# A change to a kernel

A Trainium2 kernel in raw Bass. Each change is traced through the code before it is run; then its result is given, and at the end why.

## The inputs

From the reference program:

~~~python
kernel_name = 'mk_gnn_resnorm_d1_gnn_r8_b0dc7f'
_drawn_inputs = setup_inputs
def setup_inputs(seed: int=0):
    np.random.seed(seed)
    _w = jnp.asarray
    def _rec_inputs():
        import jax
        import jax.numpy as jnp
        _gk = jax.random.key(seed)
        x = -0.000202 + 1 * jax.random.normal(jax.random.fold_in(_gk, 1), (12500, 64), jnp.float32)
        src = jax.random.randint(jax.random.fold_in(_gk, 2), (200000,), 0, 12500, jnp.int32)
        dst = jax.random.randint(jax.random.fold_in(_gk, 3), (200000,), 0, 12500, jnp.int32)
        _o = jnp.argsort(dst, stable=True)
        src = src[_o]
        dst = dst[_o]
        return (x, src, dst)
    x, src, dst = _rec_inputs()
    def _L0_gnn_setup():
        import jax, jax.numpy as jnp
        import numpy as np
        N_NODES = 12500
        N_EDGES = 150000
        HID = 64
        N_LAYERS = 3
        GAMMA = -0.45
        ZETA = 1.05
        key = jax.random.key(seed)
        ks = jax.random.split(key, 8)
        s = 0.05
        return {'features': jax.random.normal(ks[0], (N_NODES, HID), jnp.float32), 'nb_W': jax.random.normal(ks[1], (N_LAYERS, HID, HID), jnp.float32) * s, 'nb_b': jnp.zeros((N_LAYERS, HID), jnp.float32), 'self_W': jax.random.normal(ks[2], (N_LAYERS, HID, HID), jnp.float32) * s, 'self_b': jnp.zeros((N_LAYERS, HID), jnp.float32), 'att1_W': jax.random.normal(ks[3], (N_LAYERS, 2 * HID, HID), jnp.float32) * s, 'att1_b': jnp.zeros((N_LAYERS, HID), jnp.float32), 'att2_W': jax.random.normal(ks[4], (N_LAYERS, HID, 1), jnp.float32) * s, 'att2_b': jnp.zeros((N_LAYERS, 1), jnp.float32), 'row': jax.random.randint(ks[5], (N_EDGES,), 0, N_NODES, jnp.int32), 'col': jax.random.randint(ks[6], (N_EDGES,), 0, N_NODES, jnp.int32)}
    _L0_gnn_all = _L0_gnn_setup()
    _L0_gnn_in = {k: v for k, v in _L0_gnn_all.items() if k in ('nb_W', 'nb_b', 'self_W', 'self_b', 'att1_W', 'att1_b', 'att2_W', 'att2_b')}
    del _L0_gnn_all
    return {'x': x, 'src': src, 'dst': dst, 'L0_gnn_nb_W': _L0_gnn_in['nb_W'], 'L0_gnn_nb_b': _L0_gnn_in['nb_b'], 'L0_gnn_self_W': _L0_gnn_in['self_W'], 'L0_gnn_self_b': _L0_gnn_in['self_b'], 'L0_gnn_att1_W': _L0_gnn_in['att1_W'], 'L0_gnn_att1_b': _L0_gnn_in['att1_b'], 'L0_gnn_att2_W': _L0_gnn_in['att2_W'], 'L0_gnn_att2_b': _L0_gnn_in['att2_b']}
def setup_inputs(seed=0):
    import zlib
    import numpy as np
    out = dict(_drawn_inputs(seed))
    spreads = {'L0_gnn_nb_b': (0.0, 0.8),
     'L0_gnn_self_b': (0.0, 0.8),
     'L0_gnn_att1_b': (0.0, 0.8),
     'L0_gnn_att2_b': (0.0, 0.8)}
    factors = {'L0_gnn_nb_W': 8.0, 'L0_gnn_self_W': 8.0, 'L0_gnn_att1_W': 8.0, 'L0_gnn_att2_W': 8.0}
    for name, (base, spread) in spreads.items():
        noise = np.random.default_rng([zlib.crc32(name.encode()), seed]).standard_normal(out[name].shape)
        drawn = base * np.exp(spread * noise) if base else spread * noise
        out[name] = jnp.asarray(drawn.astype(out[name].dtype))
    for name, factor in factors.items():
        out[name] = (out[name] * factor).astype(out[name].dtype)
    return out
~~~

## The kernel

This version passes the check below. Parts that the changes do not touch are left out, as marked.

~~~python
import math
from contextlib import ExitStack
import concourse.bass as bass
from concourse import mybir
F32 = mybir.dt.float32
BF16 = mybir.dt.bfloat16
I32 = mybir.dt.int32
ALU = mybir.AluOpType
ACT = mybir.ActivationFunctionType
AX = mybir.AxisListType
ds = bass.ds
GAMMA, ZETA = -0.45, 1.05
PARTS = 128
def ceil_div(a, b):
    return -(-a // b)
class Steps:
    def __init__(self, sem, base=0):
        self.sem, self.base, self.n = sem, base, 0
    def mark(self, instruction):
        self.n += 1
        return instruction.then_inc(self.sem, 1)
    def wait(self, engine):
        engine.wait_ge(self.sem, self.base + self.n)
def build(nc, x, src, dst, nb_W, nb_b, self_W, self_b, att1_W, att1_b, att2_W, att2_b, out):
    NODES, HID = x.shape
    EDGES = src.shape[0]
    LAYERS = nb_W.shape[0]
    U = 8
    GRP = 4
    BLOCKS = ceil_div(NODES, PARTS)
    NODE_STEPS = ceil_div(BLOCKS, 2 * GRP)
    NB = NODE_STEPS * 2 * GRP
    FULL = NODES // PARTS
    LAST = NODES - FULL * PARTS
    EC = EDGES // PARTS
    EREST = EDGES - EC * PARTS
    SORT_STEPS = ceil_div(EC + (EREST > 0), 2 * U)
    ECP = SORT_STEPS * 2 * U
    EMPTY = ECP * PARTS - EDGES
    TILES = ceil_div(EDGES + BLOCKS * PARTS, 8 * U * PARTS) * 8 * U
    A_STEPS = TILES // (2 * U)
    QUADS = TILES // (4 * U)
    K_STEPS = 3 * QUADS
    B_BODIES = QUADS // 2
    AHEAD = 8 * U
    COL_GROUPS = ceil_div(TILES + AHEAD, PARTS)
    SLOTS = max(TILES, ceil_div(EDGES + (BLOCKS + 1) * PARTS + EMPTY, PARTS))
    NONE = BLOCKS + 1
    TABLE = NB * PARTS
    def look_step(b, i):
        return b * 8 + (4 * (i // 3) + i % 3)
    ctx = ExitStack()
    with ctx:
        def sb(name, shape, dt):
            return ctx.enter_context(nc.sbuf_tensor(name, shape, dt))
        def sem(name):
            return ctx.enter_context(nc.semaphore(name))
        def two(name):
            return [sem(f"{name}{h}") for h in range(2)]
        slot_table = nc.dram_tensor("slot_table", (PARTS * SLOTS, 2), I32, kind="Internal").ap()
        qx_table = nc.dram_tensor("qx_table", (TABLE, 2 * HID), F32, kind="Internal").ap()
        y_table = nc.dram_tensor("y_table", (TABLE, HID), F32, kind="Internal").ap()
        kept_x = nc.dram_tensor("kept_x", (3 * QUADS * PARTS, U * HID), F32, kind="Internal").ap()
        col_rows = nc.dram_tensor("col_rows", (COL_GROUPS * PARTS, PARTS), BF16, kind="Internal").ap()
# ... lines 65 to 67 left out
        iota_f = sb("iota_f", [PARTS, PARTS], F32)
# ... lines 69 to 71 left out
        after = sb("after", [PARTS, PARTS], BF16)
        before_f = sb("before_f", [PARTS, PARTS], F32)
        ident_b = sb("ident_b", [PARTS, PARTS], BF16)
        ident_f = sb("ident_f", [PARTS, PARTS], F32)
        zeros_b = sb("zeros_b", [PARTS, 512], BF16)
        ones_f = sb("ones_f", [PARTS, 1], F32)
        real_b = sb("real_b", [PARTS, 1], BF16)
        real_t = sb("real_t", [PARTS, 1], F32)
        eps = sb("eps", [PARTS, 1], F32)
        x_cur = sb("x_cur", [PARTS, NB, HID], F32)
        total = sb("total", [PARTS, NB, HID], F32)
        acc = sb("acc", [PARTS, NB + U, HID], F32)
# ... lines 84 to 88 left out
        stat = sb("stat", [PARTS, 4, NB], F32)
# ... lines 90 to 99 left out
        bucket = p3[:, 8 * ECP:9 * ECP]
        acc_flat = acc[:, :, :].rearrange("p b d -> p (b d)")
        slots_in = acc_flat[:, 0:2 * SLOTS].bitcast(I32).rearrange("p (c w) -> p c w", w=2)
        started = acc_flat[:, 2 * SLOTS:2 * SLOTS + 256].bitcast(BF16)
        counts = acc_flat[:, 2 * SLOTS + 256:2 * SLOTS + 256 + PARTS]
        lane_hits = acc_flat[:, 2 * SLOTS + 384:2 * SLOTS + 384 + ECP // 2].bitcast(BF16)
        col_lo = p3[:, 0:COL_GROUPS * PARTS]
        col_turned = p3[:, COL_GROUPS * PARTS:2 * COL_GROUPS * PARTS].rearrange("p (i e) -> p i e", e=PARTS)
        col_tmp = x_cur[:, :, :].rearrange("p b d -> p (b d)")[:, 0:TILES].bitcast(I32)
# ... lines 109 to 120 left out
        def ring(name, shape, dt):
            return [sb(f"{name}{h}", shape, dt) for h in range(2)]
# ... lines 123 to 136 left out
        def in_p3(shape, dt):
            n = math.prod(shape) * (2 if dt == F32 else 1)
            flat = p3[:, taken[0]:taken[0] + n]
            taken[0] += n
            flat = flat.bitcast(F32) if dt == F32 else flat
            return flat.rearrange("p (k m) -> p k m", m=shape[1])
# ... lines 143 to 151 left out
        cnt = sb("cnt", [PARTS, 4], F32)
        cnt_i = sb("cnt_i", [PARTS, 2], I32)
        cnt_w = sb("cnt_w", [PARTS, PARTS], F32)
        bank = [ctx.enter_context(nc.psum_tensor(f"bank{i}", [PARTS, 512], F32)) for i in range(8)]
# ... lines 156 to 162 left out
        pool_go, pe_go, dve_go, sp_go = sem("pool_go"), sem("pe_go"), sem("dve_go"), sem("sp_go")
        s_iota, s_const, s_open, s_fillsrc, s_fill = (
            sem("s_iota"), sem("s_const"), sem("s_open"), sem("s_fillsrc"), sem("s_fill"))
        s_edges_in = sem("s_edges_in")
        s_chain, s_count = sem("s_chain"), sem("s_count")
        s_hist, s_tiles, s_starts, s_blk, s_blkuse = (
            sem("s_hist"), sem("s_tiles"), sem("s_starts"), sem("s_blk"), sem("s_blkuse"))
        s_pay, s_onehot, s_rank, s_pick, s_rest, s_idx, s_scat = (
            two("s_pay"), two("s_onehot"), two("s_rank"), two("s_pick"), two("s_rest"), two("s_idx"), two("s_scat"))
        s_slot = sem("s_slot")
        s_back, s_edges = sem("s_back"), sem("s_edges")
# ... lines 174 to 182 left out
        m_rows, m_ch, m_sqrt, m_d, m_y, m_yst = (
            sem("m_rows"), sem("m_ch"), sem("m_sqrt"), sem("m_d"), sem("m_y"), sem("m_yst"))
# ... lines 185 to 187 left out
            sem("k_onehot"), sem("k_rows"), sem("k_sel"), sem("k_wt"), sem("k_w"), sem("k_xs"), sem("g_xs"),
            two("k_acc"))
        l_end = sem("l_end")
        f_ch, f_sqrt, f_out, f_done = sem("f_ch"), sem("f_sqrt"), sem("f_out"), sem("f_done")
        ROW_LOADS = 16 * (1 + (EREST > 0))
        loads = [0]
        GOT = 16 * U
        def summed(l, b, i):
            c = i % 3
            return k_o[c], l * (QUADS + (c == 2)) + (b * 2 + (i // 3 + 1 + (c == 2)))
        def joined(l, b, i):
            h = i % 2
            return k_acc[h], l * (K_STEPS // 2 + h) + (b * 3 + (i // 2 + 1 + h))
        block = ctx.enter_context(nc.Block())
        @block.sync
        def _(sp):
            def load(to, of):
                loads[0] += 16
                sp.dma_start(to, of).then_inc(s_load, 16)
# ... lines 207 to 254 left out
                def load_columns(c, at):
                    sp.dma_start(k_cols[c], col_rows[ds(at, U), :].rearrange("t e -> (t e)")
                                 .partition_broadcast(PARTS).rearrange("p (t e) -> p t e", e=PARTS)).then_inc(k_colin[c], 16)
# ... lines 258 to 267 left out
                        sp.sem_inc(sp_go, 1)
                        sp.dma_start(k_x[i % 3][:, :, :], kept_x[ds((b * 6 + i) * PARTS, PARTS), :]
                                     .rearrange("p (k d) -> p k d", k=U)).then_inc(k_xin[i % 3], 16)
            sp.wait_ge(f_out, 1)
            sp.dma_start(out[0:FULL * PARTS, :].rearrange("(b p) d -> p b d", p=PARTS),
                         total[:, 0:FULL, :]).then_inc(f_done, 16)
            if LAST:
                sp.dma_start(out[FULL * PARTS:NODES, :], total[0:LAST, FULL, :]).then_inc(f_done, 16)
            sp.wait_ge(f_done, 16 * (1 + (LAST > 0)))
        @block.gpsimd
        def _(pool):
            pool.iota(iota_i[:, :], [[1, PARTS]], base=0, channel_multiplier=0).then_inc(s_iota, 1)
            pool.iota(part_i[:, :], [[0, 1]], base=0, channel_multiplier=1).then_inc(s_iota, 1)
            pool.wait_ge(s_fill, 16)
            with pool.Fori(0, SORT_STEPS) as g:
                for h in range(2):
                    pool.wait_ge(s_pay[h], g + 1)
                    pool.wait_ge(s_idx[h], g + 1)
                    pool.sem_inc(pool_go, 1)
                    for k in range(U):
                        pool.indirect_dma_start(
                            slot_table, bass.IndirectOffsetOnAxis(ap=index[h][:, k:k + 1], axis=0),
                            pay[h][:, k, :], None).then_inc(s_scat[h], 16)
            with pool.Fori(0, LAYERS) as l:
                pool.wait_ge(n_cur, l + 1)
                pool.sem_inc(pool_go, 1)
                with pool.Fori(0, NODE_STEPS) as b:
                    n = l * NODE_STEPS + b
                    for h in range(2):
                        pool.wait_ge(n_xt[h], n)
                        pool.sem_inc(pool_go, 1)
                        pool.tensor_copy(x_step[h][:, :, :],
                                         x_cur[:, ds((b * 2 + h) * GRP, GRP), :]).then_inc(n_x[h], 1)
                for h in range(2):
                    pool.wait_ge(n_qst[h], (l + 1) * (16 * NODE_STEPS))
                pool.wait_ge(n_xst, (l + 1) * 16)
                pool.sem_inc(pool_go, 1)
                with pool.Fori(0, QUADS) as b:
                    for j in range(4):
                        h = j % 2
                        g = l * A_STEPS + (b * 2 + j // 2)
                        pool.wait_ge(a_idx[h], l * (A_STEPS + 1) + (b * 2 + (j // 2 + 1)))
                        pool.wait_ge(a_add[h], g)
                        if j != 1:
                            pool.wait_ge(a_kept[h], (g if h == 0 else l * QUADS + b + 1) * 16)
                        pool.sem_inc(pool_go, 1)
                        for k in range(U):
                            pool.indirect_dma_start(
                                got[h][:, k, :], None, qx_table,
                                bass.IndirectOffsetOnAxis(ap=index[h][:, k:k + 1], axis=0)
                            ).then_inc(a_got[h], 16)
                for h in range(2):
                    pool.wait_ge(a_kept[h], (l + 1) * (16 * [2 * QUADS, QUADS][h]))
                pool.wait_ge(m_yst, (l + 1) * 16)
                pool.sem_inc(pool_go, 1)
                with pool.Fori(0, B_BODIES) as b:
                    for j in range(2):
                        pool.wait_ge(g_idx[j], l * (B_BODIES + 1) + b + 1)
                        pool.wait_ge(g_o[j], l * B_BODIES + b)
                        pool.sem_inc(pool_go, 1)
                        for k in range(U):
                            pool.indirect_dma_start(
                                got[j][:, k, 0:HID], None, y_table,
                                bass.IndirectOffsetOnAxis(ap=index[j][:, k:k + 1], axis=0)
                            ).then_inc(g_got[j], 16)
        @block.tensor
        def _(pe):
            mm = nc.tensor.matmul
            turn = nc.tensor.transpose
            def plus(to, lhsT, rhs):
                return mm(to, lhsT, rhs, start=False, stop=True, skip_group_check=True)
            pe.wait_ge(s_const, 1)
            pe.wait_ge(s_count, BLOCKS)
            mm(bank[5][:, 0:1], counts, ones_f[:, :], start=True, stop=True).then_inc(s_hist, 1)
            pe.wait_ge(s_tiles, 1)
            mm(bank[7][:, 0:1], before_f[:, :], cnt[:, 1:2], start=True, stop=True).then_inc(s_starts, 1)
            mm(bank_s[:, 0:PARTS], cnt_w[:, :], before_f[:, :], start=True, stop=True, skip_group_check=True)
            with pe.Fori(0, SORT_STEPS) as g:
                for h in range(2):
                    pe.wait_ge(s_onehot[h], g + 1)
                    for k in range(U):
                        plus(bank_s[:, 0:PARTS], upto[:, :], onehot[h][:, k, :]).then_inc(s_rank[h], 1)
                        pe.wait_ge(s_pick[h], g * U + (k + 1))
                        plus(bank_s[:, 0:PARTS], after[:, :], onehot[h][:, k, :]).then_inc(s_rest[h], 1)
# ... lines 352 to 411 left out
                def pick_rows(j, k):
                    pe.wait_ge(k_onehot, l * (K_STEPS + 2) + k + 1)
                    for q in range(2):
                        if not isinstance(k, int):
                            pe.wait_ge(k_sel, l * (2 * (K_STEPS + 1)) + (k - 2) * 2 + (q + 1))
                        for i in range(U // 2):
                            for s in range(3):
                                last = mm(bank_d[j][q][:, i, 0:NB], onehot_t[j][:, q * (U // 2) + i, :],
                                          d3[:, s, :], start=(s == 0), stop=(s == 2))
                        last.then_inc(k_rows, 1)
                def sum_edges(to, hot, rows, at, ready, half):
                    mm(to[:, :], zeros_b[:, 0:PARTS], zeros_b[:, :], start=True, stop=True, skip_group_check=True)
                    for k in range(U):
                        if k % (U // 2) == 0:
                            pe.wait_ge(ready, half + (k // (U // 2) + 1))
                        last = plus(to[:, ds(at[k], HID)], hot[:, k, :], rows[:, k, 0:HID])
                    return last
                def spots(at):
                    pe.load(blk, spot_of[0:1, ds(at, U)])
                    return [pe.snap(r, min_val=0, max_val=(U - 1) * HID) for r in blk]
# ... lines 432 to 453 left out
        def _(act):
            a = nc.scalar
            act.wait_ge(s_edges_in, 1)
            with act.Fori(0, SORT_STEPS) as g:
                for h in range(2):
                    act.wait_ge(s_scat[h], g * GOT)
                    a.copy(pay[h][:, :, :], payload[:, ds((g * 2 + h) * U, U), :]).then_inc(s_pay[h], 1)
            for i in range(COL_GROUPS):
                act.wait_ge(t_turn, i + 1)
                a.copy(col_turned[:, i, :], bank_t[i % 2][:, 0, :]).then_inc(t_copy, 1)
            act.wait_ge(s_edges, 1)
            with act.Fori(0, LAYERS) as l:
                with act.Fori(0, NODE_STEPS) as b:
                    n = l * NODE_STEPS + b
                    for h in range(2):
                        act.wait_ge(n_xt[h], n + 1)
                        a.copy(x_t[h], bank[h][0:HID, :]).then_inc(n_xtc[h], 1)
                    for h in range(2):
                        act.wait_ge(n_f[h], n + 1)
                        act.wait_ge(n_pq[h], n)
                        a.activation(f_t[h], bank[2 + h][:, :], ACT.Relu, bias=bias_cur[:, :]).then_inc(n_fc[h], 1)
                for h in range(2):
                    act.wait_ge(g_idx[h], l * (B_BODIES + 1))
                    a.copy(index[h][:, :], col_id[:, h * U:(h + 1) * U]).then_inc(a_idx[h], 1)
                def spread_turned(h, used):
                    act.wait_ge(a_tr[h], used + 1)
                    act.wait_ge(a_p[h], used)
                    a.copy(onehot_t[h][:, :, :], bank_t[h]).then_inc(a_trc[h], 1)
                spread_turned(0, l * (A_STEPS + 1))
                with act.Fori(0, A_STEPS) as b:
                    g = l * A_STEPS + b
                    for h in range(2):
                        spread_turned(1 - h, [g, l * (A_STEPS + 1) + b + 1][h])
                        act.wait_ge(a_sum[h], g + 1)
                        a.activation(small[h][:, 1, :], small[h][:, 7, :], ACT.Exp, scale=-1.0).then_inc(a_sig[h], 1)
                        act.wait_ge(a_got[h], (g + 1) * GOT)
                        a.copy(index[h][:, :], col_id[:, ds((b * 2 + 2 + h) * U, U)]).then_inc(a_idx[h], 1)
                act.wait_ge(m_ch, l * 8 + 2)
                a.activation(stat[:, 0, :], rows_sum[:, :], ACT.Sqrt).then_inc(m_sqrt, 1)
                for j in range(2):
                    act.wait_ge(a_idx[j], (l + 1) * (A_STEPS + 1))
                    a.copy(index[j][:, :], col_id[:, (4 * j + 3) * U:(4 * j + 4) * U]).then_inc(g_idx[j], 1)
                def scale_rows(rows, by, signal):
                    for k in range(U):
                        last = a.activation(rows[:, k, 0:HID], rows[:, k, 0:HID], ACT.Copy, scale=by(k))
                        if k % (U // 2) == U // 2 - 1:
                            last.then_inc(signal, 1)
                with act.Fori(0, B_BODIES) as b:
                    for i in range(6):
                        act.wait_ge(k_xin[i % 3], (l * QUADS + (b * 2 + (i // 3 + 1))) * 16)
                        act.wait_ge(k_wt, l * (K_STEPS + 1) + b * 6 + (i + 1))
                        scale_rows(k_x[i % 3], lambda k: k_weight[i % 2][:, 1, k:k + 1], k_xs)
                        if i % 3 != 1:
                            continue
                        j = i // 3
                        act.wait_ge(g_got[j], (l * B_BODIES + b + 1) * GOT)
                        scale_rows(got[j], lambda k: mask[:, ds((b * 8 + (4 * j + 3)) * U + k, 1)], g_xs)
                        a.copy(index[j][:, :], col_id[:, ds((b * 8 + (4 * j + 11)) * U, U)]).then_inc(g_idx[j], 1)
            act.wait_ge(f_ch, 5)
            a.activation(stat[:, 2, :], stat[:, 1, :], ACT.Sqrt, bias=eps[:, :], scale=1.0 / HID).then_inc(f_sqrt, 1)
        @block.vector
        def _(dve):
            v = nc.vector
            c = Steps(s_chain)
            shift = PARTS.bit_length() - 1
            def link(instruction, steps=None):
                (steps or c).mark(instruction)
                (steps or c).wait(dve)
            v.memset(row_in[:, EC:ECP], NONE * PARTS)
            v.memset(col_in[:, EC:ECP], 0)
            v.memset(total[:, FULL:NB, :], 0.0)
            v.memset(a1_all[:, :, :], 0.0).then_inc(s_open, 1)
            v.memset(slots_in[:, :, 0], PARTS)
            v.memset(slots_in[:, :, 1], 0).then_inc(s_fillsrc, 1)
            v.memset(zeros_b[:, :], 0.0)
            v.memset(ones_f[:, :], 1.0)
            v.memset(eps[:, :], 1e-5)
            v.memset(counts, 0.0)
            for edges in (row_lo, col_hi, col_id, mask):
                v.memset(edges[:, TILES:TILES + AHEAD], 0)
            dve.wait_ge(s_iota, 2)
            v.tensor_copy(iota_b[:, :], iota_i[:, :])
            v.tensor_copy(iota_f[:, :], iota_i[:, :])
            link(v.tensor_copy(part_f[:, :], part_i[:, :]))
            v.tensor_scalar(upto[:, :], iota_f[:, :], part_f[:, :], None, ALU.is_ge)
            v.tensor_scalar(after[:, :], iota_f[:, :], part_f[:, :], None, ALU.is_lt)
            v.tensor_scalar(before_f[:, :], iota_f[:, :], part_f[:, :], None, ALU.is_gt)
            v.tensor_scalar(ident_b[:, :], iota_f[:, :], part_f[:, :], None, ALU.is_equal)
            v.tensor_scalar(ident_f[:, :], iota_f[:, :], part_f[:, :], None, ALU.is_equal)
            link(v.tensor_scalar(real_t[:, :], part_f[:, :], 0.5, None, ALU.is_gt))
            v.scalar_tensor_tensor(out=real_b[:, :], in0=part_f[:, :], scalar=float(BLOCKS) - 0.5,
                                   in1=real_t[:, :], op0=ALU.is_lt, op1=ALU.mult).then_inc(s_const, 1)
            dve.wait_ge(s_rows, ROW_LOADS)
            v.tensor_scalar(payload[:, :, 0], row_in, PARTS - 1, None, ALU.bitwise_and)
            link(v.tensor_scalar(row_in, row_in, shift, None, ALU.logical_shift_right))
            link(v.tensor_copy(bucket, row_in))
            with dve.Fori(0, BLOCKS) as b:
                v.tensor_scalar(lane_hits, bucket, iota_f[:, ds(b, 1)], 0.0, ALU.is_equal, ALU.add,
                                accum_out=counts[:, ds(b, 1)]).then_inc(s_count, 1)
                dve.wait_ge(s_count, b + 1)
            dve.wait_ge(s_load, loads[0])
            v.tensor_copy(payload[:, :, 1], col_in)
            link(v.tensor_scalar(row_in, row_in, NONE, None, ALU.is_equal))
            v.scalar_tensor_tensor(out=payload[:, :, 0], in0=row_in, scalar=float(PARTS), in1=payload[:, :, 0],
                                   op0=ALU.mult, op1=ALU.add).then_inc(s_edges_in, 1)
            dve.wait_ge(s_hist, 1)
            link(v.tensor_scalar(cnt_i[:, 0:1], bank[5][:, 0:1], float(PARTS - 1), None, ALU.add))
            link(v.tensor_scalar(cnt_i[:, 1:2], cnt_i[:, 0:1], shift, None, ALU.logical_shift_right))
            link(v.tensor_scalar(cnt[:, 1:2], cnt_i[:, 1:2], 1.0, None, ALU.max))
            link(v.tensor_scalar(cnt[:, 2:3], cnt[:, 1:2], float(PARTS), None, ALU.mult))
            v.tensor_copy(cnt_w[:, :], cnt[:, 2:3].to_broadcast([PARTS, PARTS])).then_inc(s_tiles, 1)
            def build_onehot(to, of):
                wide = [PARTS, U, PARTS]
                return v.tensor_tensor(to[:, :, :], iota_b[:, :].unsqueeze(1).to_broadcast(wide),
                                       of.unsqueeze(2).to_broadcast(wide), ALU.is_equal)
# ... lines 569 to 589 left out
            for n, at in enumerate(range(0, TILES, 512)):
                w = min(512, TILES - at)
                for q in range(0, w, PARTS):
                    m = min(PARTS, w - q)
                    last = v.tensor_scalar(started[:, q:q + m], iota_f[:, 0:m], float(at + q), cnt[:, 3:4],
                                           ALU.add, ALU.is_ge)
                last.then_inc(s_blk, 1)
                dve.wait_ge(s_blkuse, n + 1)
                link(v.tensor_copy(block_of[0:1, at:at + w], bank[5][0:1, 0:w]))
# ... lines 599 to 601 left out
            spots = spot_of[0:1, :].rearrange("p (t k) -> p t k", k=U)
            link(v.tensor_tensor(spots, by_step, by_step[:, :, 0:1].to_broadcast(steps_wide), ALU.subtract))
            link(v.tensor_scalar(spot_of[0:1, :], spot_of[0:1, :], float(HID), None, ALU.mult))
            link(v.tensor_scalar(total[:, :, :], total[:, :, :], 2.0, None, ALU.mult))
            dve.wait_ge(s_back, 16)
            slot_col = slots_in[:, 0:TILES, 1]
            v.tensor_copy(row_lo[:, 0:TILES], slots_in[:, 0:TILES, 0])
# ... lines 609 to 612 left out
            link(v.tensor_copy(col_hi[:, 0:TILES], col_tmp))
            link(v.scalar_tensor_tensor(out=col_id[:, 0:TILES], in0=col_id[:, 0:TILES], scalar=float(NB),
                                        in1=col_tmp, op0=ALU.mult, op1=ALU.add))
            v.tensor_scalar(x_cur[:, :, :], total[:, :, :], 0.5, None, ALU.mult).then_inc(s_edges, 1)
            dve.wait_ge(s_edges, 1)
            dve.wait_ge(t_table, 16)
            k_blk, g_blk = dve.alloc_register("k_blk"), dve.alloc_register("g_blk")
            with dve.Fori(0, LAYERS) as l:
                for cur, every in ((w_cur, w_all), (a1_cur, a1_all), (b1_cur, b1_all), (a2_cur, a2_all)):
                    v.tensor_copy(cur[:, :], every[:, ds(l, 1), :].rearrange("p o d -> p (o d)"))
                v.tensor_copy(bias_cur[:, :], bias_all[:, ds(l, 1)])
                v.tensor_copy(b2_cur[:, :], b2_all[:, ds(l, 1)]).then_inc(n_cur, 1)
                dve.wait_ge(n_cur, l + 1)
                dve.sem_inc(dve_go, 1)
                with dve.Fori(0, NODE_STEPS) as b:
                    n = l * NODE_STEPS + b
                    for h in range(2):
# ... lines 630 to 642 left out
                        e.mark(v.tensor_tensor(part[:, :, 2, :], rest[h][:, 1], part[:, :, 1, :], ALU.subtract))
                def spread_onehot(h, at, freed):
                    dve.wait_ge(a_row[h], freed)
                    build_onehot(onehot[h], row_lo[:, ds(at, U)]).then_inc(a_onehot[h], 1)
                spread_onehot(0, 0, l * A_STEPS)
                with dve.Fori(0, A_STEPS) as b:
                    g = l * A_STEPS + b
                    for h in range(2):
                        at = (b * 2 + h) * U
# ... lines 652 to 671 left out
                        link(v.tensor_tensor(sm[:, 4, :], sm[:, 3, :], m3[:, :, 0], ALU.subtract), e)
                        link(v.tensor_copy(m3[:, :, 1], sm[:, 4, :]), e)
                        v.tensor_tensor(m3[:, :, 2], sm[:, 4, :], m3[:, :, 1], ALU.subtract).then_inc(a_m3[h], 1)
                e = Steps(m_ch, l * 8)
                dve.wait_ge(m_rows, l + 1)
                sums = bank_r[:, 0:4 * NB].rearrange("p (b s) -> p b s", s=4)
                link(v.tensor_reduce(rows_sum[:, :], sums[:, :, 0:3], AX.X, ALU.add), e)
# ... lines 679 to 682 left out
                d_wide = d_node[:, :].unsqueeze(2).to_broadcast([PARTS, NB, HID])
                v.tensor_tensor(x_cur[:, :, :], x_cur[:, :, :], d_wide, ALU.mult).then_inc(m_y, 1)
                link(v.tensor_copy(d3[:, 0, :], d_node[:, :]), e)
                link(v.tensor_tensor(stat[:, 2, :], d_node[:, :], d3[:, 0, :], ALU.subtract), e)
                link(v.tensor_copy(d3[:, 1, :], stat[:, 2, :]), e)
                v.tensor_tensor(d3[:, 2, :], stat[:, 2, :], d3[:, 1, :], ALU.subtract).then_inc(m_d, 1)
                e.mark(v.memset(acc[:, :, :], 0.0))
                def look_onehot(c, j, k, turn):
                    dve.wait_ge(k_colin[c], turn * 16)
                    if not isinstance(k, int):
                        dve.wait_ge(k_rows, l * (2 * (K_STEPS + 2)) + (k - 1) * 2)
                    v.tensor_scalar(onehot_t[j][:, :, :], k_cols[c], part_f[:, :], None,
                                    ALU.is_equal).then_inc(k_onehot, 1)
                def look_up(j, k, at):
                    for q in range(2):
                        dve.wait_ge(k_rows, l * (2 * (K_STEPS + 2)) + k * 2 + (q + 1))
                        if q == 0 and not isinstance(k, int):
                            dve.wait_ge(k_sel, l * (2 * (K_STEPS + 1)) + k * 2)
                        for i in range(q * (U // 2), (q + 1) * (U // 2)):
                            last = v.scalar_tensor_tensor(
                                out=picked[:, i, :], in0=iota_b[:, 0:NB], scalar=col_hi[:, ds(at + i, 1)],
                                in1=bank_d[j][q][:, i % (U // 2), 0:NB], op0=ALU.is_equal, op1=ALU.mult,
                                accum_out=k_weight[j][:, 0, i:i + 1])
                        last.then_inc(k_sel, 1)
                    dve.wait_ge(k_sel, l * (2 * (K_STEPS + 1)) + k * 2 + 2)
                    v.tensor_tensor(k_weight[j][:, 1, :], k_weight[j][:, 0, :], mask[:, ds(at, U)],
                                    ALU.mult).then_inc(k_wt, 1)
                def join(blk, sums):
                    first = dve.snap(blk, min_val=0, max_val=BLOCKS - 1)
                    some = acc[:, ds(first, U), :].rearrange("p b d -> p (b d)")
                    return v.tensor_tensor(some, some, sums[:, :], ALU.add)
                def join_last(b, i):
                    if i % 3 == 0:
                        dve.wait_ge(g_acc, l * QUADS + (b * 2 + i // 3))
                    dve.wait_ge(*joined(l, b, i - 2))
                    dve.wait_ge(*summed(l, b, i - 1))
                    join(k_blk, bank[1 + (i - 1) % 2]).then_inc(k_acc[(i - 1) % 2], 1)
                for i in range(2):
                    look_onehot(i, i, i, l * (2 * B_BODIES + 1) + 1)
                look_up(0, 0, 0)
                build_onehot(k_hot[0], row_lo[:, 0:U]).then_inc(k_w, 1)
                e.wait(dve)
                dve.sem_inc(dve_go, 1)
                dve.load(k_blk, block_of[0:1, 0:1])
                with dve.Fori(0, B_BODIES) as b:
                    for i in range(6):
# ... lines 729 to 741 left out
                        if i % 3 == 2:
                            dve.load(g_blk, block_of[0:1, ds(at_g, 1)])
                            dve.wait_ge(*joined(l, b, i - 1))
                            dve.wait_ge(g_o[i // 3], l * B_BODIES + b + 1)
                            join(g_blk, bank[3]).then_inc(g_acc, 1)
                join_last(B_BODIES, 0)
                dve.wait_ge(*joined(l, B_BODIES, -1))
                dve.wait_ge(k_rows, (l + 1) * (2 * (K_STEPS + 2)))
                dve.wait_ge(m_yst, (l + 1) * 16)
                v.tensor_tensor(x_cur[:, :, :], acc[:, 0:NB, :], d_wide, ALU.mult).then_inc(l_end, 1)
                dve.wait_ge(l_end, l * 2 + 1)
                v.tensor_tensor(total[:, :, :], total[:, :, :], x_cur[:, :, :], ALU.add).then_inc(l_end, 1)
                dve.wait_ge(l_end, l * 2 + 2)
            e = Steps(f_ch)
            wide = [PARTS, NB, HID]
            link(v.tensor_reduce(stat[:, 0, :], total[:, :, :], AX.X, ALU.add), e)
            link(v.tensor_scalar(stat[:, 3, :], stat[:, 0, :], 1.0 / HID, None, ALU.mult), e)
            link(v.tensor_tensor(total[:, :, :], total[:, :, :], stat[:, 3, :].unsqueeze(2).to_broadcast(wide),
                                 ALU.subtract), e)
            link(v.tensor_tensor(acc[:, 0:NB, :], total[:, :, :], total[:, :, :], ALU.mult), e)
            link(v.tensor_reduce(stat[:, 1, :], acc[:, 0:NB, :], AX.X, ALU.add), e)
            dve.wait_ge(f_sqrt, 1)
            link(v.reciprocal(stat[:, 0, :], stat[:, 2, :]), e)
            v.tensor_tensor(total[:, :, :], total[:, :, :], stat[:, 0, :].unsqueeze(2).to_broadcast(wide),
                            ALU.mult).then_inc(f_out, 1)
NAMES = {"x": "x", "src": "src", "dst": "dst", "L0_gnn_nb_W": "nb_W", "L0_gnn_nb_b": "nb_b",
         "L0_gnn_self_W": "self_W", "L0_gnn_self_b": "self_b", "L0_gnn_att1_W": "att1_W",
         "L0_gnn_att1_b": "att1_b", "L0_gnn_att2_W": "att2_W", "L0_gnn_att2_b": "att2_b"}
def kernel(**inputs):
# ... lines 771 to 775 left out
    for name, arg in NAMES.items():
        a = np.ascontiguousarray(inputs[name])
        arrays[f"in_{arg}"] = a
        args[arg] = nc.dram_tensor(f"in_{arg}", a.shape, mybir.dt.from_np(a.dtype), kind="ExternalInput").ap()
    shape = inputs["x"].shape
    args["out"] = nc.dram_tensor("out_0", shape, F32, kind="ExternalOutput").ap()
# ... lines 782 to 785 left out
~~~

## The check

Each version is built for the chip and then run in the instruction-level simulator with its race detector on. The run must end, and the outputs must be finite and agree with the reference within bounds. A version can fail by a data race, a semaphore race, a deadlock, NaN or inf, wrong values, a read of memory that it has not written, or a refusal by the build. The simulator fills memory that was never written with NaN and refuses most reads of bytes that still belong to an earlier tile. The race detector takes semaphore waits and drains, with what follows from them, as order. Queue order serves between TensorE's matmuls and transposes, except in the row-tile case below; on another engine it does not order a compute instruction's write after an earlier compute instruction's read, whatever the distance. It also counts as data races, when nothing orders them, two engines on one PSUM bank and 32-partition quadrant, reads included; two matmuls from different row tiles of one tiling mode into one bank and quadrant; and two Pool instructions in which different Q7 cores both read or both write the same 16 partitions, the cores being counted from each operand's start partition. A wait on an engine's compute instruction covers its earlier compute instructions. Most reads of SBUF or PSUM bytes last written under another tensor's name are refused, padding included.

## Change 1, to the kernel above

~~~diff
--- before.py
+++ after.py
@@ -30,6 +30,7 @@
     BLOCKS = ceil_div(NODES, PARTS)
     NODE_STEPS = ceil_div(BLOCKS, 2 * GRP)
     NB = NODE_STEPS * 2 * GRP
+    PIECES = 8 if NB % 8 == 0 else 2
     FULL = NODES // PARTS
     LAST = NODES - FULL * PARTS
     EC = EDGES // PARTS
@@ -46,6 +47,7 @@
     COL_GROUPS = ceil_div(TILES + AHEAD, PARTS)
     SLOTS = max(TILES, ceil_div(EDGES + (BLOCKS + 1) * PARTS + EMPTY, PARTS))
     NONE = BLOCKS + 1
+    HIST_STEPS = ceil_div(BLOCKS, 2)
     TABLE = NB * PARTS
     def look_step(b, i):
         return b * 8 + (4 * (i // 3) + i % 3)
@@ -74,7 +76,6 @@
         ident_b = sb("ident_b", [PARTS, PARTS], BF16)
         ident_f = sb("ident_f", [PARTS, PARTS], F32)
         zeros_b = sb("zeros_b", [PARTS, 512], BF16)
-        ones_f = sb("ones_f", [PARTS, 1], F32)
         real_b = sb("real_b", [PARTS, 1], BF16)
         real_t = sb("real_t", [PARTS, 1], F32)
         eps = sb("eps", [PARTS, 1], F32)
@@ -101,8 +102,10 @@
         acc_flat = acc[:, :, :].rearrange("p b d -> p (b d)")
         slots_in = acc_flat[:, 0:2 * SLOTS].bitcast(I32).rearrange("p (c w) -> p c w", w=2)
         started = acc_flat[:, 2 * SLOTS:2 * SLOTS + 256].bitcast(BF16)
-        counts = acc_flat[:, 2 * SLOTS + 256:2 * SLOTS + 256 + PARTS]
-        lane_hits = acc_flat[:, 2 * SLOTS + 384:2 * SLOTS + 384 + ECP // 2].bitcast(BF16)
+        down = acc_flat[:, 2 * SLOTS + 256:2 * SLOTS + 256 + PARTS]
+        band = acc_flat[:, 2 * SLOTS + 384:2 * SLOTS + 384 + PARTS].bitcast(BF16)
+        hits = [acc_flat[:, 2 * SLOTS + 512 + h * ECP // 2:2 * SLOTS + 512 + (h + 1) * ECP // 2].bitcast(BF16)
+                for h in range(2)]
         col_lo = p3[:, 0:COL_GROUPS * PARTS]
         col_turned = p3[:, COL_GROUPS * PARTS:2 * COL_GROUPS * PARTS].rearrange("p (i e) -> p i e", e=PARTS)
         col_tmp = x_cur[:, :, :].rearrange("p b d -> p (b d)")[:, 0:TILES].bitcast(I32)
@@ -164,7 +167,7 @@
         s_iota, s_const, s_open, s_fillsrc, s_fill = (
             sem("s_iota"), sem("s_const"), sem("s_open"), sem("s_fillsrc"), sem("s_fill"))
         s_edges_in = sem("s_edges_in")
-        s_chain, s_count = sem("s_chain"), sem("s_count")
+        s_chain, s_hits, s_hitsum = sem("s_chain"), two("s_hits"), two("s_hitsum")
         s_hist, s_tiles, s_starts, s_blk, s_blkuse = (
             sem("s_hist"), sem("s_tiles"), sem("s_starts"), sem("s_blk"), sem("s_blkuse"))
         s_pay, s_onehot, s_rank, s_pick, s_rest, s_idx, s_scat = (
@@ -188,10 +191,13 @@
             sem("k_onehot"), sem("k_rows"), sem("k_sel"), sem("k_wt"), sem("k_w"), sem("k_xs"), sem("g_xs"),
             two("k_acc"))
         l_end = sem("l_end")
-        f_ch, f_sqrt, f_out, f_done = sem("f_ch"), sem("f_sqrt"), sem("f_out"), sem("f_done")
+        f_ch, f_mid, f_sq, f_var, f_sqrt, f_out, f_done = (
+            sem("f_ch"), sem("f_mid"), sem("f_sq"), sem("f_var"), sem("f_sqrt"), sem("f_out"), sem("f_done"))
         ROW_LOADS = 16 * (1 + (EREST > 0))
         loads = [0]
         GOT = 16 * U
+        def piece(c):
+            return slice(c * (NB // PIECES), (c + 1) * (NB // PIECES))
         def summed(l, b, i):
             c = i % 3
             return k_o[c], l * (QUADS + (c == 2)) + (b * 2 + (i // 3 + 1 + (c == 2)))
@@ -268,12 +274,18 @@
                         sp.sem_inc(sp_go, 1)
                         sp.dma_start(k_x[i % 3][:, :, :], kept_x[ds((b * 6 + i) * PARTS, PARTS), :]
                                      .rearrange("p (k d) -> p k d", k=U)).then_inc(k_xin[i % 3], 16)
-            sp.wait_ge(f_out, 1)
-            sp.dma_start(out[0:FULL * PARTS, :].rearrange("(b p) d -> p b d", p=PARTS),
-                         total[:, 0:FULL, :]).then_inc(f_done, 16)
-            if LAST:
-                sp.dma_start(out[FULL * PARTS:NODES, :], total[0:LAST, FULL, :]).then_inc(f_done, 16)
-            sp.wait_ge(f_done, 16 * (1 + (LAST > 0)))
+            done = 0
+            for c in range(PIECES):
+                first, end = piece(c).start, min(piece(c).stop, FULL)
+                sp.wait_ge(f_out, c + 1)
+                if first < end:
+                    sp.dma_start(out[first * PARTS:end * PARTS, :].rearrange("(b p) d -> p b d", p=PARTS),
+                                 total[:, first:end, :]).then_inc(f_done, 16)
+                    done += 16
+                if LAST and piece(c).start <= FULL < piece(c).stop:
+                    sp.dma_start(out[FULL * PARTS:NODES, :], total[0:LAST, FULL, :]).then_inc(f_done, 16)
+                    done += 16
+            sp.wait_ge(f_done, done)
         @block.gpsimd
         def _(pool):
             pool.iota(iota_i[:, :], [[1, PARTS]], base=0, channel_multiplier=0).then_inc(s_iota, 1)
@@ -337,8 +349,16 @@
             def plus(to, lhsT, rhs):
                 return mm(to, lhsT, rhs, start=False, stop=True, skip_group_check=True)
             pe.wait_ge(s_const, 1)
-            pe.wait_ge(s_count, BLOCKS)
-            mm(bank[5][:, 0:1], counts, ones_f[:, :], start=True, stop=True).then_inc(s_hist, 1)
+            mm(bank[5][:, :], zeros_b[:, 0:PARTS], zeros_b[:, :], start=True, stop=True, skip_group_check=True)
+            with pe.Fori(0, HIST_STEPS) as b:
+                for h in range(2):
+                    pe.wait_ge(s_hits[h], b + 1)
+                    for at in range(0, ECP, 512):
+                        w = min(512, ECP - at)
+                        last = plus(bank[5][:, 0:w], band[:, ds(b * 2 + (PARTS - 2 * HIST_STEPS + h), PARTS)],
+                                    hits[h][:, at:at + w])
+                    last.then_inc(s_hitsum[h], 1)
+            plus(bank[5][:, 0:8], zeros_b[:, 0:PARTS], zeros_b[:, 0:8]).then_inc(s_hist, 1)
             pe.wait_ge(s_tiles, 1)
             mm(bank[7][:, 0:1], before_f[:, :], cnt[:, 1:2], start=True, stop=True).then_inc(s_starts, 1)
             mm(bank_s[:, 0:PARTS], cnt_w[:, :], before_f[:, :], start=True, stop=True, skip_group_check=True)
@@ -509,8 +529,13 @@
                         act.wait_ge(g_got[j], (l * B_BODIES + b + 1) * GOT)
                         scale_rows(got[j], lambda k: mask[:, ds((b * 8 + (4 * j + 3)) * U + k, 1)], g_xs)
                         a.copy(index[j][:, :], col_id[:, ds((b * 8 + (4 * j + 11)) * U, U)]).then_inc(g_idx[j], 1)
-            act.wait_ge(f_ch, 5)
-            a.activation(stat[:, 2, :], stat[:, 1, :], ACT.Sqrt, bias=eps[:, :], scale=1.0 / HID).then_inc(f_sqrt, 1)
+            for c in range(PIECES):
+                some = piece(c)
+                act.wait_ge(f_mid, c + 1)
+                a.activation(acc[:, some, :], total[:, some, :], ACT.Square).then_inc(f_sq, 1)
+                act.wait_ge(f_var, c + 1)
+                a.activation(stat[:, 2, some], stat[:, 1, some], ACT.Sqrt, bias=eps[:, :],
+                             scale=1.0 / HID).then_inc(f_sqrt, 1)
         @block.vector
         def _(dve):
             v = nc.vector
@@ -526,15 +551,17 @@
             v.memset(slots_in[:, :, 0], PARTS)
             v.memset(slots_in[:, :, 1], 0).then_inc(s_fillsrc, 1)
             v.memset(zeros_b[:, :], 0.0)
-            v.memset(ones_f[:, :], 1.0)
             v.memset(eps[:, :], 1e-5)
-            v.memset(counts, 0.0)
+            v.memset(band[:, 0:PARTS - 1], 0.0)
+            v.memset(band[:, PARTS - 1:PARTS], 1.0)
+            v.memset(band[:, PARTS:2 * PARTS], 0.0)
             for edges in (row_lo, col_hi, col_id, mask):
                 v.memset(edges[:, TILES:TILES + AHEAD], 0)
             dve.wait_ge(s_iota, 2)
             v.tensor_copy(iota_b[:, :], iota_i[:, :])
             v.tensor_copy(iota_f[:, :], iota_i[:, :])
             link(v.tensor_copy(part_f[:, :], part_i[:, :]))
+            v.tensor_scalar(down, iota_f[:, :], -1.0, float(PARTS - 1), ALU.mult, ALU.add)
             v.tensor_scalar(upto[:, :], iota_f[:, :], part_f[:, :], None, ALU.is_ge)
             v.tensor_scalar(after[:, :], iota_f[:, :], part_f[:, :], None, ALU.is_lt)
             v.tensor_scalar(before_f[:, :], iota_f[:, :], part_f[:, :], None, ALU.is_gt)
@@ -547,17 +574,19 @@
             v.tensor_scalar(payload[:, :, 0], row_in, PARTS - 1, None, ALU.bitwise_and)
             link(v.tensor_scalar(row_in, row_in, shift, None, ALU.logical_shift_right))
             link(v.tensor_copy(bucket, row_in))
-            with dve.Fori(0, BLOCKS) as b:
-                v.tensor_scalar(lane_hits, bucket, iota_f[:, ds(b, 1)], 0.0, ALU.is_equal, ALU.add,
-                                accum_out=counts[:, ds(b, 1)]).then_inc(s_count, 1)
-                dve.wait_ge(s_count, b + 1)
+            with dve.Fori(0, HIST_STEPS) as b:
+                for h in range(2):
+                    dve.wait_ge(s_hitsum[h], b)
+                    v.tensor_scalar(hits[h], bucket, down[:, ds(b * 2 + (PARTS - 2 * HIST_STEPS + h), 1)], None,
+                                    ALU.is_equal).then_inc(s_hits[h], 1)
             dve.wait_ge(s_load, loads[0])
             v.tensor_copy(payload[:, :, 1], col_in)
             link(v.tensor_scalar(row_in, row_in, NONE, None, ALU.is_equal))
             v.scalar_tensor_tensor(out=payload[:, :, 0], in0=row_in, scalar=float(PARTS), in1=payload[:, :, 0],
                                    op0=ALU.mult, op1=ALU.add).then_inc(s_edges_in, 1)
             dve.wait_ge(s_hist, 1)
-            link(v.tensor_scalar(cnt_i[:, 0:1], bank[5][:, 0:1], float(PARTS - 1), None, ALU.add))
+            link(v.tensor_reduce(cnt[:, 0:1], bank[5][:, :], AX.X, ALU.add))
+            link(v.tensor_scalar(cnt_i[:, 0:1], cnt[:, 0:1], float(PARTS - 1), None, ALU.add))
             link(v.tensor_scalar(cnt_i[:, 1:2], cnt_i[:, 0:1], shift, None, ALU.logical_shift_right))
             link(v.tensor_scalar(cnt[:, 1:2], cnt_i[:, 1:2], 1.0, None, ALU.max))
             link(v.tensor_scalar(cnt[:, 2:3], cnt[:, 1:2], float(PARTS), None, ALU.mult))
@@ -602,7 +631,6 @@
             spots = spot_of[0:1, :].rearrange("p (t k) -> p t k", k=U)
             link(v.tensor_tensor(spots, by_step, by_step[:, :, 0:1].to_broadcast(steps_wide), ALU.subtract))
             link(v.tensor_scalar(spot_of[0:1, :], spot_of[0:1, :], float(HID), None, ALU.mult))
-            link(v.tensor_scalar(total[:, :, :], total[:, :, :], 2.0, None, ALU.mult))
             dve.wait_ge(s_back, 16)
             slot_col = slots_in[:, 0:TILES, 1]
             v.tensor_copy(row_lo[:, 0:TILES], slots_in[:, 0:TILES, 0])
@@ -613,7 +641,7 @@
             link(v.tensor_copy(col_hi[:, 0:TILES], col_tmp))
             link(v.scalar_tensor_tensor(out=col_id[:, 0:TILES], in0=col_id[:, 0:TILES], scalar=float(NB),
                                         in1=col_tmp, op0=ALU.mult, op1=ALU.add))
-            v.tensor_scalar(x_cur[:, :, :], total[:, :, :], 0.5, None, ALU.mult).then_inc(s_edges, 1)
+            v.tensor_copy(x_cur[:, :, :], total[:, :, :]).then_inc(s_edges, 1)
             dve.wait_ge(s_edges, 1)
             dve.wait_ge(t_table, 16)
             k_blk, g_blk = dve.alloc_register("k_blk"), dve.alloc_register("g_blk")
@@ -623,7 +651,7 @@
                 v.tensor_copy(bias_cur[:, :], bias_all[:, ds(l, 1)])
                 v.tensor_copy(b2_cur[:, :], b2_all[:, ds(l, 1)]).then_inc(n_cur, 1)
                 dve.wait_ge(n_cur, l + 1)
-                dve.sem_inc(dve_go, 1)
+                v.tensor_tensor(total[:, :, :], total[:, :, :], x_cur[:, :, :], ALU.add).then_inc(l_end, 1)
                 with dve.Fori(0, NODE_STEPS) as b:
                     n = l * NODE_STEPS + b
                     for h in range(2):
@@ -645,6 +673,7 @@
                     dve.wait_ge(a_row[h], freed)
                     build_onehot(onehot[h], row_lo[:, ds(at, U)]).then_inc(a_onehot[h], 1)
                 spread_onehot(0, 0, l * A_STEPS)
+                v.memset(acc[:, :, :], 0.0).then_inc(l_end, 1)
                 with dve.Fori(0, A_STEPS) as b:
                     g = l * A_STEPS + b
                     for h in range(2):
@@ -686,7 +715,6 @@
                 link(v.tensor_tensor(stat[:, 2, :], d_node[:, :], d3[:, 0, :], ALU.subtract), e)
                 link(v.tensor_copy(d3[:, 1, :], stat[:, 2, :]), e)
                 v.tensor_tensor(d3[:, 2, :], stat[:, 2, :], d3[:, 1, :], ALU.subtract).then_inc(m_d, 1)
-                e.mark(v.memset(acc[:, :, :], 0.0))
                 def look_onehot(c, j, k, turn):
                     dve.wait_ge(k_colin[c], turn * 16)
                     if not isinstance(k, int):
@@ -721,7 +749,7 @@
                     look_onehot(i, i, i, l * (2 * B_BODIES + 1) + 1)
                 look_up(0, 0, 0)
                 build_onehot(k_hot[0], row_lo[:, 0:U]).then_inc(k_w, 1)
-                e.wait(dve)
+                dve.wait_ge(l_end, l * 3 + 2)
                 dve.sem_inc(dve_go, 1)
                 dve.load(k_blk, block_of[0:1, 0:1])
                 with dve.Fori(0, B_BODIES) as b:
@@ -749,21 +777,25 @@
                 dve.wait_ge(k_rows, (l + 1) * (2 * (K_STEPS + 2)))
                 dve.wait_ge(m_yst, (l + 1) * 16)
                 v.tensor_tensor(x_cur[:, :, :], acc[:, 0:NB, :], d_wide, ALU.mult).then_inc(l_end, 1)
-                dve.wait_ge(l_end, l * 2 + 1)
-                v.tensor_tensor(total[:, :, :], total[:, :, :], x_cur[:, :, :], ALU.add).then_inc(l_end, 1)
-                dve.wait_ge(l_end, l * 2 + 2)
+                dve.wait_ge(l_end, l * 3 + 3)
             e = Steps(f_ch)
-            wide = [PARTS, NB, HID]
-            link(v.tensor_reduce(stat[:, 0, :], total[:, :, :], AX.X, ALU.add), e)
-            link(v.tensor_scalar(stat[:, 3, :], stat[:, 0, :], 1.0 / HID, None, ALU.mult), e)
-            link(v.tensor_tensor(total[:, :, :], total[:, :, :], stat[:, 3, :].unsqueeze(2).to_broadcast(wide),
-                                 ALU.subtract), e)
-            link(v.tensor_tensor(acc[:, 0:NB, :], total[:, :, :], total[:, :, :], ALU.mult), e)
-            link(v.tensor_reduce(stat[:, 1, :], acc[:, 0:NB, :], AX.X, ALU.add), e)
-            dve.wait_ge(f_sqrt, 1)
-            link(v.reciprocal(stat[:, 0, :], stat[:, 2, :]), e)
-            v.tensor_tensor(total[:, :, :], total[:, :, :], stat[:, 0, :].unsqueeze(2).to_broadcast(wide),
-                            ALU.mult).then_inc(f_out, 1)
+            wide = [PARTS, NB // PIECES, HID]
+            for c in range(PIECES + 1):
+                if c < PIECES:
+                    some = piece(c)
+                    mean = stat[:, 3, some].unsqueeze(2).to_broadcast(wide)
+                    link(v.tensor_tensor(total[:, some, :], total[:, some, :], x_cur[:, some, :], ALU.add), e)
+                    link(v.tensor_reduce(stat[:, 0, some], total[:, some, :], AX.X, ALU.add), e)
+                    link(v.tensor_scalar(stat[:, 3, some], stat[:, 0, some], 1.0 / HID, None, ALU.mult), e)
+                    v.tensor_tensor(total[:, some, :], total[:, some, :], mean, ALU.subtract).then_inc(f_mid, 1)
+                if c > 0:
+                    some = piece(c - 1)
+                    scale = stat[:, 0, some].unsqueeze(2).to_broadcast(wide)
+                    dve.wait_ge(f_sq, c)
+                    v.tensor_reduce(stat[:, 1, some], acc[:, some, :], AX.X, ALU.add).then_inc(f_var, 1)
+                    dve.wait_ge(f_sqrt, c)
+                    link(v.reciprocal(stat[:, 0, some], stat[:, 2, some]), e)
+                    v.tensor_tensor(total[:, some, :], total[:, some, :], scale, ALU.mult).then_inc(f_out, 1)
 NAMES = {"x": "x", "src": "src", "dst": "dst", "L0_gnn_nb_W": "nb_W", "L0_gnn_nb_b": "nb_b",
          "L0_gnn_self_W": "self_W", "L0_gnn_self_b": "self_b", "L0_gnn_att1_W": "att1_W",
          "L0_gnn_att1_b": "att1_b", "L0_gnn_att2_W": "att2_W", "L0_gnn_att2_b": "att2_b"}
~~~

### Trace

1. The diff, hunk by hunk.
 - Constants: `PIECES`, `HIST_STEPS`, `piece()`. `ones_f` goes.
 - `acc_flat` scratch: `counts` and `lane_hits` become `down`, `band` and `hits[0..1]`.
 - Semaphores: `s_count` becomes `s_hits[h]`, `s_hitsum[h]`; new `f_mid`, `f_sq`, `f_var`.
 - SP: the output is stored by pieces on `f_out` and `f_done`.
 - PE: the histogram is accumulated in `bank[5]`, all 512 columns.
 - ACT: the tail gets a Square into `acc` and a Sqrt per piece.
 - DVE set-up: memsets of `band`, a write of `down`, a new histogram loop, a reduce of `bank[5]` into `cnt[:, 0:1]`.
 - DVE: the doubling of `total` is removed and `x_cur` becomes a plain copy.
 - DVE layer: `total += x_cur` moves to the layer's start, and the memset of `acc` moves before the A loop, from `e.mark` (`m_ch`) to `l_end`. The `l_end` stride becomes 3.
 - DVE tail: worked by pieces on `f_ch`.

2. Sizes. NODES 12500 gives BLOCKS 98, NODE_STEPS 13, NB 104, PIECES 8 (13 blocks each), FULL 97, LAST 84. EC is 1562, EREST 64, SORT_STEPS 98, ECP 1568, SLOTS 1667, HIST_STEPS 49. In `acc_flat` (112*64 = 7168 floats), `slots_in` ends at 3334, `started` at 3590, `down` at 3718, `band` at 3846, `hits` at 4630 and 5414. All fits and nothing overlaps.

3. Does the histogram count the right bucket? `band` holds its one at column 127. The slice starts at s = 2b+30+h, from 30 (b=0, h=0) through 79 (b=24, h=1) to 127 (b=48, h=1), ending at most at column 255. The output row with the one is m = 127-s, and `down[s]` is 127-s. Rows 97 down to 0 each get their own bucket. Padding has bucket 99, which no step compares. Chunks are 512, 512, 512 and 32 wide, and the reduce over 512 columns sums them. The counts are small exact integers. This closes.

4. Are the accumulation bits right? `mm(bank[5][:, :], zeros_b..., start=True)` writes all 512 columns of all quadrants, so by the Trainium skill's PSUM page the later writes without the first flag add. The closing `plus` adds zero and raises `s_hist`. DVE reads the bank only after `dve.wait_ge(s_hist, 1)`, and PE then waits on `s_tiles`, which follows the reduce through links.

5. Are `hits`, `band` and `down` ordered? `band` and `zeros_b` precede the instruction that raises `s_const`, and PE waits on that. `down` precedes `link(...real_t...)`, whose wait covers it; it reads `iota_f`, covered by the link on `part_f`. In trip b DVE waits `s_hitsum[h] >= b`, then writes `hits[h]`; PE waits `s_hits[h] >= b+1`. Trip 0 passes at 0, trip 24 needs 24 finished reads, trip 48 needs 48. No increment can run ahead of its waiter. Clean.

6. Does the new sum have the same value? Before, `total` was 2x plus the three layer outputs. Now layer 0 adds x to x, layers 1 and 2 add x1 and x2, and the tail adds x3. The terms agree. The read of `x_cur` at the layer's start is separated from the later `x_cur` multiply by DVE's own chain waits, `link(v.tensor_reduce(rows_sum...), e)` among them.

7. Is `l_end` consistent? Each layer raises it for `total`, for the memset and for the final `x_cur`: three. The waits are `l * 3 + 2` and `l * 3 + 3`; for l=0 these are 2 and 3, for l=1 5 and 6, for l=2 8 and 9. The previous layer's read of `acc` is covered by the last wait before the next memset. Whether left-out lines place other scratch in `acc` cannot be seen. The printed users leave it free there.

8. The removed `e.mark(v.memset(acc...))` was also an increment of `m_ch`. Does any count depend on it? The layer still starts the chain with `e = Steps(m_ch, l * 8)`, and ACT still has `act.wait_ge(m_ch, l * 8 + 2)`. No hunk touches either. The stride of 8 claims eight increments per layer.
 Printed increments before the change: the reduce into `rows_sum`, the copy to `d3[:, 0, :]`, the subtract into `stat[:, 2, :]`, the copy to `d3[:, 1, :]`, and the memset: five. `m_y` and `m_d` are other semaphores.
 Lines 679 to 682 are left out. Their share follows from the version that passes: its `link` waits and `e.wait(dve)` need exactly base plus count. With fewer than eight in all, layer 1 would never meet its first wait. With more, layer 1's first wait would already be met by layer 0's increments and its chain would be unordered. So they hold three, and the old total is eight. ACT's `l * 8 + 2` fits this, with one mark between the reduce and the Sqrt.

9. Could another line replace the lost increment? The old `e.wait(dve)` before the K loop is also gone. In the K body a `Steps` mark would execute several times in each layer, so it could not stand for the one lost increment of the stride of 8. The diff changes nothing in lines 679 to 682 or 729 to 741. The memset's increment now goes to `l_end`. The new count of `m_ch` is seven per layer.

10. Run with seven. Layer 0: base 0, the links' waits go up to 7, ACT waits for 2; all met, and `m_ch` ends at 7. Layer 1: base 8. `link(v.tensor_reduce(rows_sum...), e)` raises `m_ch` to 8, then DVE waits for `8 + 1 = 9`. The next increment of `m_ch` stands behind this wait on DVE itself. ACT waits for 10 before its Sqrt. Neither can proceed. PE, Pool and SP then run dry behind `m_d` and `m_y`. Layer 2 and the tail are never reached.

11. Remaining places, briefly. In the tail each piece's Square waits on `f_mid`, the DVE reduce on `f_sq`, the Sqrt on `f_var`, the reciprocal on `f_sqrt`. SP stores seven whole pieces of 13 blocks, then blocks 91 to 96, and the 84 rows of block 97; `done` is 8*16+16 = 144, which matches nine DMAs. The `s_chain` total gains one link (the reduce) and loses one (the doubling). No fault appears here.

12. Weighing. The histogram and layer 0 show no fault in the printed lines. The chain of layer 1 is one increment short on every schedule, because the stride `l * 8` was kept while one of eight marks left `m_ch`. The left-out lines are pinned to three marks by the passing version. The forecast is a hang in layer 1, with DVE waiting on `m_ch` for 9 while it stands at 8.

Verdict before the run: it deadlocks (chance of passing: 4 in 100).

### Result

The version deadlocked.

~~~text
DeadlockException: Deadlock detected!
simulate(): machine quiescent with 8 timeline(s) still parked — deadlock:
  Core 0: DVE waits for an instruction of its own.
  The program has branches, so an instruction said to be still to come may never run.
  Core 0: DVE is stuck at I-3742 (TensorScalarPtr, kernel.py:708): m_ch (Sem187) is 8 and must be >= 9. DVE I-3736 (TensorReduce, kernel.py:707) adds 1 on each pass of its loop, and DVE is stuck in that loop at I-3742; 6 more instructions would add to it.
  Core 0: SP is stuck at I-177 (DMACopy, kernel.py:257): m_y (Sem190) is 1 and must be >= 2. DVE I-3752 (TensorTensor, kernel.py:713) adds 1 on each pass of its loop, and DVE is stuck in that loop at I-3742.
  Core 0: PL is stuck at I-672 (EventSemaphore): m_yst (Sem191) is 16 and must be >= 32. SP I-177 (DMACopy, kernel.py:257) adds 16 on each pass of its loop, and SP is stuck in that loop at I-177.
  Core 0: ACT is stuck at I-2906 (Activation, kernel.py:512): m_ch (Sem187) is 8 and must be >= 10. DVE I-3736 (TensorReduce, kernel.py:707) adds 1 on each pass of its loop, and DVE is stuck in that loop at I-3742; 6 more instructions would add to it.
  Core 0: PE is stuck at I-4846 (FusedRegOps, just before kernel.py:439): m_d (Sem189) is 1 and must be >= 2. DVE I-3765 (TensorTensor, kernel.py:717) adds 1 on each pass of its loop, and DVE is stuck in that loop at I-3742.
~~~

## Trying a fix

Steps 8 to 10 of the trace found this fault. The message confirms them: DVE's wait of `link(v.tensor_reduce(rows_sum...), e)` sees `m_ch` at 8 and needs 9, and ACT needs 10. The repair is a stride of seven in both the `Steps` base and ACT's wait.

~~~diff
--- before.py
+++ after.py
@@ -509,5 +509,5 @@
                         act.wait_ge(a_got[h], (g + 1) * GOT)
                         a.copy(index[h][:, :], col_id[:, ds((b * 2 + 2 + h) * U, U)]).then_inc(a_idx[h], 1)
-                act.wait_ge(m_ch, l * 8 + 2)
+                act.wait_ge(m_ch, l * 7 + 2)
                 a.activation(stat[:, 0, :], rows_sum[:, :], ACT.Sqrt).then_inc(m_sqrt, 1)
                 for j in range(2):
@@ -702,5 +702,5 @@
                         link(v.tensor_copy(m3[:, :, 1], sm[:, 4, :]), e)
                         v.tensor_tensor(m3[:, :, 2], sm[:, 4, :], m3[:, :, 1], ALU.subtract).then_inc(a_m3[h], 1)
-                e = Steps(m_ch, l * 8)
+                e = Steps(m_ch, l * 7)
                 dve.wait_ge(m_rows, l + 1)
                 sums = bank_r[:, 0:4 * NB].rearrange("p (b s) -> p b s", s=4)
~~~

Layer 0 leaves `m_ch` at 7, so in layer 1 DVE's first link waits for 8 and ACT for 9; layer 2 starts at 14. The memset of `acc` keeps its own cover in `l_end` at `l * 3 + 2`. The remaining risks are a left-out user of `m_ch`, scratch held in `acc` across the A loop, and a fault in the tail, which no run has reached yet. The printed lines show none, so a pass is likely. Chance of passing: 89 in 100.

The patched version passed the check.

The pass confirms stride seven for `m_ch` in all three layers, and that nothing else in the check fails; the patched version was not run on a chip. The patch cures the fault: each wait again names its own layer's increments. It adds no order and gives up no part of the change. The two edits were tested together, so neither is proven alone. The printed lines show no other place that uses this stride.

## Why change 1 failed

The base of a `Steps` chain must equal the increments that the earlier passes made, and every other engine's wait on that semaphore must use the same stride. The rule comes from the code: `wait` asks for `self.base + self.n`, and `n` starts from 0 in each layer's chain. Before the change the marked memset of `acc` made the eighth increment, which kept stride 8 true.

A chip would hang too: the Trainium skill's page on debugging hangs lists unsatisfiable semaphore waits as a cause.

The trace in hindsight. The forecast was right. Steps 8 and 10 decided it and hold. Step 8 inferred three marks in the left-out lines 679 to 682 from the passing version's stride; the message's reduce plus "6 more instructions" gives seven, which settles that, and with it step 9's question about a hidden replacement mark. Step 7 left open whether unseen lines use `acc` as scratch. The failing run stops in layer 1, but the patched version, with only the strides changed, passes, so for the checker the moved memset, the histogram of steps 3 to 5 and the tail of step 11 hold.

To carry over. When a change adds, moves or deletes an instruction that marks a semaphore chain inside a loop, recount the increments per pass and compare them with every per-pass stride, on the issuing engine and on others that wait on that semaphore.
